# Start-up waits of the Tensor and Vector engines, the PE warm-up length, and the unroll of the softmax unit loop on the Tensor engine

A Trainium2 kernel in raw Bass, reviewed for correctness before it was run.

## The reference

~~~python
import numpy as np
import jax
import jax.numpy as jnp
def _softmax(x, axis=-1):
    return jax.nn.softmax(x, axis=axis)
def _gelu(x):
    return jax.nn.gelu(x, approximate=True)
def _silu(x):
    return jax.nn.silu(x)
def _sigmoid(x):
    return jax.nn.sigmoid(x)
def _layernorm(x, axis=-1, eps=1e-05):
    m = jnp.mean(x, axis=axis, keepdims=True)
    v = jnp.var(x, axis=axis, keepdims=True)
    return (x - m) / jnp.sqrt(v + eps)
def _scatter_add(tgt, idx, src, axis=0):
    return tgt.at[idx].add(src)
def _segment_sum(src, seg, n):
    return jax.ops.segment_sum(src, seg, n)
kernel_name = 'mk_macaron_d2_jaxref_r8_a8c8f8'
def setup_inputs(seed: int=0):
    np.random.seed(seed)
    _w = jnp.asarray
    def _L0_attn_setup():
        import jax, jax.numpy as jnp
        import numpy as np
        B, N, D = (2, 1024, 128)
        H = 16
        HD = D // H
        EPS = 1e-06
        def _feature_map(a):
            return jax.nn.elu(a) + 1.0
        key = jax.random.key(seed)
        ks = jax.random.split(key, 5)
        scale = 1.0 / np.sqrt(D)
        return {'x': jax.random.normal(ks[0], (B, N, D), dtype=jnp.float32), 'Wq': jax.random.normal(ks[1], (D, D), dtype=jnp.float32) * scale, 'Wk': jax.random.normal(ks[2], (D, D), dtype=jnp.float32) * scale, 'Wv': jax.random.normal(ks[3], (D, D), dtype=jnp.float32) * scale, 'Wo': jax.random.normal(ks[4], (D, D), dtype=jnp.float32) * scale}
    _L0_attn_in = _L0_attn_setup()
    def _L0_ffn_setup():
        import jax, jax.numpy as jnp
        import numpy as np
        B, T, D, E, TOP_K = (4, 512, 128, 8, 2)
        CAPACITY_FACTOR = 1.5
        key = jax.random.key(seed)
        k1, k2, k3 = jax.random.split(key, 3)
        x = jax.random.normal(k1, (B, T, D), dtype=jnp.float32)
        Wr = jax.random.normal(k2, (E, D), dtype=jnp.float32) * 0.02
        We = jax.random.normal(k3, (E, D, D), dtype=jnp.float32) * 0.02
        return {'x': x, 'Wr': Wr, 'We': We}
    _L0_ffn_in = _L0_ffn_setup()
    def _L1_attn_setup():
        import jax, jax.numpy as jnp
        import numpy as np
        import math
        D_MODEL = 128
        NUM_HEADS = 16
        D_K = D_MODEL // NUM_HEADS
        B, S = (2, 256)
        def _linear_weight(key, out_f, in_f):
            return jax.random.normal(key, (out_f, in_f), jnp.float32) * math.sqrt(2.0 / in_f)
        key = jax.random.key(seed)
        ks = jax.random.split(key, 5)
        x = jax.random.normal(ks[0], (B, S, D_MODEL), jnp.float32)
        return {'x': x, 'Wq': _linear_weight(ks[1], D_MODEL, D_MODEL), 'bq': jnp.zeros((D_MODEL,), jnp.float32), 'Wk': _linear_weight(ks[2], D_MODEL, D_MODEL), 'bk': jnp.zeros((D_MODEL,), jnp.float32), 'Wv': _linear_weight(ks[3], D_MODEL, D_MODEL), 'bv': jnp.zeros((D_MODEL,), jnp.float32), 'Wo': _linear_weight(ks[4], D_MODEL, D_MODEL), 'bo': jnp.zeros((D_MODEL,), jnp.float32)}
    _L1_attn_in = _L1_attn_setup()
    def _L1_ffn_setup():
        import jax, jax.numpy as jnp
        import numpy as np
        B, S, D, E, H = (4, 256, 128, 8, 512)
        key = jax.random.key(seed)
        ks = jax.random.split(key, 7)
        scale_d = 1.0 / np.sqrt(D)
        scale_h = 1.0 / np.sqrt(H)
        return {'x': jax.random.normal(ks[0], (B, S, D), dtype=jnp.float32), 'Wr': jax.random.uniform(ks[1], (D, E), jnp.float32, -scale_d, scale_d), 'br': jnp.zeros((E,), jnp.float32), 'W1': jax.random.uniform(ks[2], (E, D, H), jnp.float32, -scale_d, scale_d), 'b1': jax.random.uniform(ks[3], (E, H), jnp.float32, -scale_d, scale_d), 'W2': jax.random.uniform(ks[4], (E, H, D), jnp.float32, -scale_h, scale_h), 'b2': jax.random.uniform(ks[5], (E, D), jnp.float32, -scale_h, scale_h)}
    _L1_ffn_in = _L1_ffn_setup()
    _d = {'L0_attn_x': _L0_attn_in['x'], 'L0_attn_Wq': _L0_attn_in['Wq'], 'L0_attn_Wk': _L0_attn_in['Wk'], 'L0_attn_Wv': _L0_attn_in['Wv'], 'L0_attn_Wo': _L0_attn_in['Wo'], 'L0_ffn_Wr': _L0_ffn_in['Wr'], 'L0_ffn_We': _L0_ffn_in['We'], 'L1_attn_Wq': _L1_attn_in['Wq'], 'L1_attn_bq': _L1_attn_in['bq'], 'L1_attn_Wk': _L1_attn_in['Wk'], 'L1_attn_bk': _L1_attn_in['bk'], 'L1_attn_Wv': _L1_attn_in['Wv'], 'L1_attn_bv': _L1_attn_in['bv'], 'L1_attn_Wo': _L1_attn_in['Wo'], 'L1_attn_bo': _L1_attn_in['bo'], 'L1_ffn_Wr': _L1_ffn_in['Wr'], 'L1_ffn_br': _L1_ffn_in['br'], 'L1_ffn_W1': _L1_ffn_in['W1'], 'L1_ffn_b1': _L1_ffn_in['b1'], 'L1_ffn_W2': _L1_ffn_in['W2'], 'L1_ffn_b2': _L1_ffn_in['b2']}
    _x0 = _d['L0_attn_x']
    _d['L0_attn_x'] = jax.random.normal(jax.random.fold_in(jax.random.key(seed), 1), (1, 2048, 128), dtype=_x0.dtype)
    del _x0
    return _d
def reference(L0_attn_x, L0_attn_Wq, L0_attn_Wk, L0_attn_Wv, L0_attn_Wo, L0_ffn_Wr, L0_ffn_We, L1_attn_Wq, L1_attn_bq, L1_attn_Wk, L1_attn_bk, L1_attn_Wv, L1_attn_bv, L1_attn_Wo, L1_attn_bo, L1_ffn_Wr, L1_ffn_br, L1_ffn_W1, L1_ffn_b1, L1_ffn_W2, L1_ffn_b2):
    def _L0_attn_ref(x, Wq, Wk, Wv, Wo):
        import jax, jax.numpy as jnp
        import numpy as np
        B, N, D = (2, 1024, 128)
        H = 16
        HD = D // H
        EPS = 1e-06
        def _feature_map(a):
            return jax.nn.elu(a) + 1.0
        b, n, d = x.shape
        q = _feature_map((x @ Wq.T).reshape(b, n, H, HD))
        k = _feature_map((x @ Wk.T).reshape(b, n, H, HD))
        v = (x @ Wv.T).reshape(b, n, H, HD)
        kv = jnp.einsum('bnhd,bnhm->bhdm', k, v)
        k_sum = k.sum(axis=1)
        numerator = jnp.einsum('bnhd,bhdm->bnhm', q, kv)
        denominator = jnp.einsum('bnhd,bhd->bnh', q, k_sum)[..., None]
        out = numerator / (denominator + EPS)
        out = out.reshape(b, n, d)
        return out @ Wo.T
    def _L0_ffn_ref(x, Wr, We):
        import jax, jax.numpy as jnp
        import numpy as np
        B, T, D, E, TOP_K = (4, 512, 128, 8, 2)
        CAPACITY_FACTOR = 1.5
        Bb, Tt, Dd = x.shape
        Ee = Wr.shape[0]
        K = TOP_K
        C = int(Tt * K / Ee * CAPACITY_FACTOR) + 1
        logits = jnp.einsum('btd,ed->bte', x, Wr)
        top_vals, top_idx = jax.lax.top_k(logits, K)
        w = jax.nn.softmax(top_vals, axis=-1)
        flat_e = top_idx.reshape(Bb, Tt * K)
        oh = jax.nn.one_hot(flat_e, Ee, dtype=jnp.int32)
        pos_all = jnp.cumsum(oh, axis=1) - oh
        pos = jnp.take_along_axis(pos_all, flat_e[..., None], axis=-1)[..., 0]
        keep = pos < C
        b_idx = jnp.arange(Bb, dtype=jnp.int32)[:, None]
        dst = (b_idx * Ee + flat_e) * C + pos
        dst = jnp.where(keep, dst, Bb * Ee * C).reshape(-1)
        x_rep = jnp.repeat(x, K, axis=1).reshape(-1, Dd)
        buf = jnp.zeros((Bb * Ee * C, Dd), dtype=x.dtype).at[dst].add(x_rep, mode='drop')
        expert_in = buf.reshape(Bb, Ee, C, Dd)
        expert_out = jnp.einsum('becd,edf->becf', expert_in, We)
        gathered = jnp.take(expert_out.reshape(Bb * Ee * C, Dd), dst, axis=0, mode='fill', fill_value=0.0)
        gathered = gathered.reshape(Bb, Tt, K, Dd)
        out = jnp.einsum('btk,btkd->btd', w, gathered)
        return out
    def _L1_attn_ref(x, Wq, bq, Wk, bk, Wv, bv, Wo, bo):
        import jax, jax.numpy as jnp
        import numpy as np
        import math
        D_MODEL = 128
        NUM_HEADS = 16
        D_K = D_MODEL // NUM_HEADS
        B, S = (2, 256)
        def _linear_weight(key, out_f, in_f):
            return jax.random.normal(key, (out_f, in_f), jnp.float32) * math.sqrt(2.0 / in_f)
        b, s, _ = x.shape
        q = jnp.einsum('bsd,ed->bse', x, Wq) + bq
        k = jnp.einsum('bsd,ed->bse', x, Wk) + bk
        v = jnp.einsum('bsd,ed->bse', x, Wv) + bv
        q = q.reshape(b, s, NUM_HEADS, D_K).transpose(0, 2, 1, 3)
        k = k.reshape(b, s, NUM_HEADS, D_K).transpose(0, 2, 1, 3)
        v = v.reshape(b, s, NUM_HEADS, D_K).transpose(0, 2, 1, 3)
        scores = jnp.einsum('bhqd,bhkd->bhqk', q, k) / math.sqrt(D_K)
        attn = jax.nn.softmax(scores, axis=-1)
        out = jnp.einsum('bhqk,bhkd->bhqd', attn, v)
        out = out.transpose(0, 2, 1, 3).reshape(b, s, D_MODEL)
        return jnp.einsum('bsd,ed->bse', out, Wo) + bo
    def _L1_ffn_ref(x, Wr, br, W1, b1, W2, b2):
        import jax, jax.numpy as jnp
        import numpy as np
        B, S, D, E, H = (4, 256, 128, 8, 512)
        route_logits = jnp.einsum('bsd,de->bse', x, Wr) + br
        routing_weights = jax.nn.softmax(route_logits, axis=-1)
        selected_expert = jnp.argmax(routing_weights, axis=-1)
        num_experts = W1.shape[0]
        out = jnp.zeros_like(x)
        for e in range(num_experts):
            h = jax.nn.gelu(jnp.einsum('bsd,dh->bsh', x, W1[e]) + b1[e], approximate=False)
            y = jnp.einsum('bsh,hd->bsd', h, W2[e]) + b2[e]
            out = jnp.where((selected_expert == e)[..., None], y, out)
        return out
    x = L0_attn_x
    x = x + 0.5 * _L0_ffn_ref(_layernorm(x, axis=-1), L0_ffn_Wr, L0_ffn_We)
    x = x + _L0_attn_ref(_layernorm(x, axis=-1), L0_attn_Wq, L0_attn_Wk, L0_attn_Wv, L0_attn_Wo)
    x = x + 0.5 * _L0_ffn_ref(_layernorm(x, axis=-1), L0_ffn_Wr, L0_ffn_We)
    x = x + 0.5 * _L1_ffn_ref(_layernorm(x, axis=-1), L1_ffn_Wr, L1_ffn_br, L1_ffn_W1, L1_ffn_b1, L1_ffn_W2, L1_ffn_b2)
    x = x + _L1_attn_ref(_layernorm(x, axis=-1), L1_attn_Wq, L1_attn_bq, L1_attn_Wk, L1_attn_bk, L1_attn_Wv, L1_attn_bv, L1_attn_Wo, L1_attn_bo)
    x = x + 0.5 * _L1_ffn_ref(_layernorm(x, axis=-1), L1_ffn_Wr, L1_ffn_br, L1_ffn_W1, L1_ffn_b1, L1_ffn_W2, L1_ffn_b2)
    return x
_drawn_inputs = setup_inputs
def setup_inputs(seed=0):
    import zlib
    import numpy as np
    out = dict(_drawn_inputs(seed))
    spreads = {'L1_attn_bq': (0.0, 0.1),
     'L1_attn_bk': (0.0, 0.8),
     'L1_attn_bv': (0.0, 0.1),
     'L1_attn_bo': (0.0, 0.1),
     'L1_ffn_br': (0.0, 0.1)}
    factors = {'L1_ffn_b1': 2.881}
    for name, (base, spread) in spreads.items():
        noise = np.random.default_rng([zlib.crc32(name.encode()), seed]).standard_normal(out[name].shape)
        drawn = base * np.exp(spread * noise) if base else spread * noise
        out[name] = jnp.asarray(drawn.astype(out[name].dtype))
    for name, factor in factors.items():
        out[name] = (out[name] * factor).astype(out[name].dtype)
    return out
~~~

## The kernel before

This version passed the check below.

Parts that the change does not touch are left out, as marked.

~~~python
from contextlib import ExitStack
import concourse.bass as bass
from concourse import mybir
F32 = mybir.dt.float32
BF16 = mybir.dt.bfloat16
I32 = mybir.dt.int32
U32 = mybir.dt.uint32
ALU = mybir.AluOpType
ACT = mybir.ActivationFunctionType
AX = mybir.AxisListType
P = 128
D = 128
N = 2048
T = N // P
BANK = 512
NC = N // BANK
TC = BANK // P
NORM_SPLIT = 10
EPS = 1e-5
E = 8
CAP = int(N * 2 / E * 1.5) + 1
BIG = 3.0e38
LA_EPS = 1e-6
H = 16
HD = D // H
HID = 512
HC = HID // P
ROW = D + 1
TOKENS_KEPT = 8
W1_COLS = HID + HC
NT = N // P + E
SCALE = float(HD) ** -0.5
LAYERS = ["top2", "linear", "top2", "top1", "softmax", "top1"]
GH = 4
UNITS = (H // GH) * NC
TERMS = 9
KROWS = TERMS * HD
KFULL = KROWS + 2
PAD_FROM = KROWS // 32 * 32
KEY_TILES = N // P
STEPS = KEY_TILES * GH
RING = 8
SLOTS = GH * TC * 2
FIRST_AHEAD = 4
AHEAD = 8
def macaron(nc, x_in, wq0, wk0, wv0, wo0, wr0, we0, wq1, bq1, wk1, bk1, wv1, bv1, wo1, bo1,
            wr1, br1, w11, b11, w21, b21, out):
    with ExitStack() as ctx:
        def sb(name, shape, dt=F32):
            return ctx.enter_context(nc.sbuf_tensor(name, shape, dt))
        def sem(name):
            return ctx.enter_context(nc.semaphore(name))
        X = sb("X", [P, N])
        XN = sb("XN", [P, N])
        XT = sb("XT", [P, N])
# ... lines 56 to 61 left out
        QKV_BIAS = sb("QKV_BIAS", [P, 3])
# ... lines 63 to 87 left out
        probs = sb("probs", [P, RING * BANK])
        osb = sb("osb", [P, UNITS * BANK])
        VCUR = sb("VCUR", [P, 2 * KEY_TILES * GH * 32])
        blank_rows = osb[:, 0:NT * ROW].rearrange("p (j r) -> p j r", r=ROW)
        VALL = XN
        psum = ctx.enter_context(nc.psum_tensor("psum", [P, 8 * BANK], F32))
        def bank(b, n=1):
            return psum[:, b * BANK:(b + n) * BANK]
        sorted_in = {k: nc.dram_tensor(f"sorted_in{k}", [NT * P, ROW], F32, kind="Internal").ap()
                     for k, kind in enumerate(LAYERS) if kind == "top1"}
        y_dram = nc.dram_tensor("y_rows", [N + NT * P, D], F32, kind="Internal").ap()
        q_dram = nc.dram_tensor("q_parts", [H, 3, HD, N], BF16, kind="Internal").ap()
        k_dram = nc.dram_tensor("k_parts", [3, D, N], BF16, kind="Internal").ap()
# ... lines 101 to 106 left out
        x_loaded = [sem(f"x_loaded{c}") for c in range(NC)]
        consts_done = sem("consts_done")
        w_router = sem("w_router")
        w_top2 = sem("w_top2")
# ... lines 111 to 117 left out
        CONSTS = 24
        stats_done, moments, var_ready, std_ready, normed, turned, xt_ready = (
            sem(n) for n in ("stats_done", "moments", "var_ready", "std_ready", "normed", "turned", "xt_ready"))
        offset_ready, normed_too = sem("offset_ready"), sem("normed_too")
        MOMENTS = 7
# ... lines 123 to 147 left out
        S = [layer_sems(k, kind) for k, kind in enumerate(LAYERS)]
        def wait_x(eng, k, t):
# ... lines 150 to 155 left out
            elif S[k - 1]["kind"] == "top1":
                eng.wait_ge(S[k - 1]["added"], 3 * (t // 4) + min(t % 4 + 1, 3))
                if t >= 3:
                    eng.wait_ge(S[k - 1]["pool_steps"], 1 + (t + 1) // 4)
            else:
                eng.wait_ge(S[k - 1]["added"], t // TC + 1)
        ROWS_AT = 2 * N
# ... lines 163 to 166 left out
        def norm_vector(vec, s):
# ... lines 168 to 170 left out
            for t in range(T):
                wait_x(vec, s["k"], t)
                nc.vector.bn_stats(st[:, t, :], X[:, t * P:(t + 1) * P]).then_inc(stats_done, 1)
            vec.wait_ge(stats_done, s["k"] * T + T)
            nc.vector.tensor_tensor(mean_sum, mean_even, mean_odd, ALU.add).then_inc(moments, 1)
            nc.vector.tensor_tensor(mean_dif, mean_even, mean_odd, ALU.subtract).then_inc(moments, 1)
            nc.vector.tensor_tensor(m2, m2_even, m2_odd, ALU.add).then_inc(moments, 1)
            vec.wait_ge(moments, s["k"] * MOMENTS + 2)
            nc.vector.tensor_tensor(dif2, mean_dif, mean_dif, ALU.mult).then_inc(moments, 1)
            nc.vector.tensor_scalar(mean, mean_sum, 0.5, None, ALU.mult).then_inc(moments, 1)
            vec.wait_ge(moments, s["k"] * MOMENTS + 4)
            nc.vector.scalar_tensor_tensor(out=dvar, in0=dif2, scalar=D / 4, in1=m2, op0=ALU.mult,
                                           op1=ALU.add).then_inc(moments, 1)
            vec.wait_ge(moments, s["k"] * MOMENTS + 6)
            nc.vector.tensor_scalar(var, dvar, 1.0 / D, EPS, ALU.mult, ALU.add).then_inc(var_ready, 1)
            vec.wait_ge(std_ready, s["k"] + 1)
            nc.vector.reciprocal(rstd, std).then_inc(moments, 1)
            vec.wait_ge(moments, s["k"] * MOMENTS + 7)
            nc.vector.scalar_tensor_tensor(out=offset, in0=mean, scalar=-1.0, in1=rstd, op0=ALU.mult,
                                           op1=ALU.mult).then_inc(offset_ready, 1)
            for t in range(NORM_SPLIT):
                nc.vector.tensor_scalar(xn_tile(s, t), X[:, t * P:(t + 1) * P], mean[:, t:t + 1],
                                        rstd[:, t:t + 1], ALU.subtract, ALU.mult).then_inc(normed, 1)
        def norm_scalar(act, s):
            act.wait_ge(var_ready, s["k"] + 1)
            nc.scalar.activation(col(7), col(6), ACT.Sqrt).then_inc(std_ready, 1)
            rstd, offset = col(8), col(9)
            act.wait_ge(offset_ready, s["k"] + 1)
            for t in range(NORM_SPLIT, T):
                nc.scalar.activation(xn_tile(s, t), X[:, t * P:(t + 1) * P], ACT.Identity,
                                     bias=offset[:, t:t + 1], scale=rstd[:, t:t + 1]).then_inc(normed_too, 1)
            for c in range(NC):
                act.wait_ge(turned, s["k"] * NC + c + 1)
                nc.scalar.activation(XT[:, c * BANK:(c + 1) * BANK], bank(c), ACT.Copy).then_inc(xt_ready, 1)
        def warm_up(n):
            for _ in range(n):
                nc.tensor.matmul(bank(0), ones[:, :], ones[:, :].unsqueeze(1).broadcast_to([P, BANK // P, P]),
                                 start=True, stop=True)
        def norm_tensor(pe, s):
            pe.wait_ge(consts_done, CONSTS)
            pe.wait_ge(stats_done, s["k"] * T + T - 3)
            warm_up(8)
            for c in range(NC):
                wait_normed(pe, s, TC * (c + 1))
                for i in range(TC):
                    t = c * TC + i
                    mm = nc.tensor.transpose(psum[:, t * P:(t + 1) * P], xn_tile(s, t), ident[:, :])
                mm.then_inc(turned, 1)
        LG = bank(6)[:, 0:T * E]
        RANK = bank(7)[:, 0:(T + 1) * E]
        def logits_tensor(pe, s, w):
            if w is WR0:
                pe.wait_ge(w_router, 16)
            else:
                pe.wait_ge(w_top1, 16 * 5)
            for t in range(T):
                pe.wait_ge(xt_ready, s["k"] * NC + t // TC + 1)
                mm = nc.tensor.matmul(LG[:, t * E:(t + 1) * E], XT[:, t * P:(t + 1) * P], w[:, :],
                                      start=True, stop=True)
            mm.then_inc(s["logits_ready"], 1)
        def ranks_tensor(pe, s):
            pe.wait_ge(s["mask_ready"], 1)
            nc.tensor.matmul(RANK, upper[:, :], mask[:, :], start=True, stop=False)
            for d in range(1, T + 1):
                mm = nc.tensor.matmul(RANK[:, d * E:], ones[:, :], mask[:, 0:(T + 1 - d) * E],
                                      start=False, stop=(d == T))
            mm.then_inc(s["ranks_ready"], 1)
        def pick(vec, s, n, logits, largest, one_hot, work, work_max):
            nc.vector.tensor_reduce(largest, logits, AX.X, ALU.max).then_inc(s["routing"], 1)
            vec.wait_ge(s["routing"], n + 1)
            nc.vector.tensor_tensor(work, logits, over_experts(largest), ALU.is_equal).then_inc(s["routing"], 1)
            vec.wait_ge(s["routing"], n + 2)
            nc.vector.tensor_tensor(work, work, desc[:, :].rearrange("p (t e) -> p t e", e=E),
                                    ALU.mult).then_inc(s["routing"], 1)
            vec.wait_ge(s["routing"], n + 3)
            nc.vector.tensor_reduce(work_max, work, AX.X, ALU.max).then_inc(s["routing"], 1)
            vec.wait_ge(s["routing"], n + 4)
            nc.vector.tensor_tensor(one_hot, work, over_experts(work_max), ALU.is_equal).then_inc(s["routing"], 1)
            vec.wait_ge(s["routing"], n + 5)
            return n + 5
        ADD_ORDER = [(e, 2) for e in range(E // 2)]
        for e in range(E // 2):
            ADD_ORDER += [(e + E // 2, 2), (e, 3)]
        ADD_ORDER += [(e, 3) for e in range(E // 2, E)]
        def top2_tensor(pe, s):
            norm_tensor(pe, s)
            logits_tensor(pe, s, WR0)
            pe.wait_ge(w_top2, 16)
            def experts(t):
                u = t % 4
                if t >= 4 and u < 2:
                    pe.wait_ge(s["weighted"], E * (2 * (t // 4 - 1) + u + 1))
                if t >= 4 and u >= 2:
                    pe.wait_ge(s["added"], 16 * (t // 4 - 1) + ADD_ORDER.index((E - 1, u)) + 1)
                for half in range(2):
                    mm = nc.tensor.matmul(bank(2 * u + half), XT[:, t * P:(t + 1) * P],
                                          WE0[:, half * BANK:(half + 1) * BANK], start=True, stop=True)
                mm.then_inc(s["y_ready"], 1)
            pe.wait_ge(xt_ready, s["k"] * NC + NC)
            for t in range(2):
                experts(t)
            ranks_tensor(pe, s)
# ... lines 273 to 276 left out
        def top2_vector(vec, s):
# ... lines 278 to 308 left out
            vec.wait_ge(s["gate_ready"], 1)
            with vec.Fori(0, T // 4) as i:
                for e, u in ADD_ORDER:
                    if e == 0:
                        vec.wait_ge(s["y_ready"], i * 4 + (u + 1))
                    else:
                        vec.wait_ge(s["added"], i * 16 + (ADD_ORDER.index((e - 1, u)) + 1))
                    x_tile = X[:, bass.ds(i * (4 * P) + u * P, P)]
# ... lines 317 to 322 left out
        def top2_scalar(act, s):
# ... lines 324 to 326 left out
            act.wait_ge(s["gate_ready"], 1)
            with act.Fori(0, T // 4) as i:
                for u in (0, 1):
                    act.wait_ge(s["y_ready"], i * 4 + (u + 1))
# ... lines 331 to 335 left out
        def top2_gpsimd(pool, s):
            with pool.Fori(0, T // 4) as i:
                step = 0
                for experts in (4, 2, 1):
                    for u in (0, 1):
                        if experts == 4:
                            pool.wait_ge(s["weighted"], i * (2 * E) + E * (u + 1))
                        else:
                            pool.wait_ge(s["added_too"], i * 8 + (step - 1))
                        to = weighted_at(i, u, 0, experts)
# ... lines 346 to 353 left out
        QF = arena[:, 0:N]
        KF = arena[:, N:2 * N]
        VF = arena[:, 2 * N:2 * N + T * (D + 1)].rearrange("p (t d) -> p t d", d=D + 1)
        la = 3 * N + 64
        QNEG = arena[:, la:la + 2 * BANK]
        KNEG = arena[:, la + 2 * BANK:la + 4 * BANK]
        KV = arena[:, la + 4 * BANK:la + 4 * BANK + D + H]
        DEN = arena[:, la + 5 * BANK:la + 5 * BANK + 2 * TC * H]
        ON = arena[:, la + 6 * BANK:la + 8 * BANK]
        ONT = arena[:, la + 8 * BANK:la + 10 * BANK]
# ... lines 364 to 371 left out
        def linear_tensor(pe, s):
            norm_tensor(pe, s)
            pe.wait_ge(w_linear, 16 * 4)
            for c in range(NC):
                pe.wait_ge(xt_ready, s["k"] * NC + c + 1)
                nc.tensor.matmul(q_bank(c), WQKV0[:, 0:D], XT[:, c * BANK:(c + 1) * BANK],
                                 start=True, stop=True).then_inc(s["q_raw"], 1)
                for pair in range(2):
                    n = 2 * c + pair
# ... lines 381 to 383 left out
                    for i in range(2):
                        t = 2 * n + i
                        mm = nc.tensor.matmul(kv_bank(n)[:, i * 2 * D:(i + 1) * 2 * D],
                                              XT[:, t * P:(t + 1) * P], WQKV0[:, D:3 * D],
                                              start=True, stop=True)
                    mm.then_inc(s["kv_raw"], 1)
            pe.wait_ge(s["q_done"], 1)
# ... lines 391 to 397 left out
            def numerators(c):
                if c >= 2:
                    pe.wait_ge(s["o_ready"], 2 * (c - 1))
                for i in range(TC):
                    t = c * TC + i
                    at = (i % 2) * (D + H)
                    mm = nc.tensor.matmul(bank(1 + 2 * (c % 2) + i // 2)[:, at:at + D + H], QF[:, t * P:(t + 1) * P],
                                          KV, start=True, stop=True)
                mm.then_inc(s["num_ready"], 1)
            def turn(c):
# ... lines 408 to 414 left out
            def project(c):
# ... lines 416 to 418 left out
                for i in range(TC):
                    at = (c % 2) * BANK + i * P
                    mm = nc.tensor.matmul(bank(6 + c % 2)[:, i * D:(i + 1) * D], ONT[:, at:at + P],
                                          WO0[:, :], start=True, stop=True)
                mm.then_inc(s["out_ready"], 1)
            pe.wait_ge(s["kv_blocks"], 2)
# ... lines 425 to 433 left out
        def linear_vector(vec, s):
# ... lines 435 to 463 left out
            vec.wait_ge(s["kv_sum"], 1)
            vec.wait_ge(consts_done, CONSTS)
            nc.vector.tensor_tensor(KV[:, 0:D], bank(4)[:, 0:D], block_diag[:, :], ALU.mult).then_inc(s["kv_blocks"], 1)
            nc.vector.tensor_scalar(KV[:, D:].unsqueeze(2), block_diag[:, :].rearrange("p (h d) -> p h d", d=HD)[:, :, 0:1],
# ... lines 468 to 512 left out
        XS_IN = [arena[:, o + u * ROW:o + (u + 1) * ROW] for u in range(4)]
        o += 4 * ROW
        XS = [arena[:, o + u * P:o + (u + 1) * P] for u in range(2)]
        o += 2 * P
        YS = [arena[:, o + u * D:o + (u + 1) * D] for u in range(4)]
        HB = [probs[:, u * HID:(u + 1) * HID] for u in range(2)]
        HG = [probs[:, (2 + u) * HID:(3 + u) * HID] for u in range(2)]
# ... lines 520 to 523 left out
        YG = XT
        def sorted_steps(eng, step):
            for j in range(6):
                step(j, j % 4, True, j)
            with eng.Fori(0, (NT - 8) // 4) as i:
                for j in range(6, 10):
                    step(i * 4 + j, j % 4, False, None)
# ... lines 531 to 580 left out
        def top1_vector(vec, s):
# ... lines 582 to 623 left out
            def rows_out(j, v):
                nc.vector.tensor_copy(XS[v % 2], bank(v % 2)[:, 0:P]).then_inc(s["xs_ready"], 1)
                at = slice(j % TOKENS_KEPT, j % TOKENS_KEPT + 1) if isinstance(j, int) else bass.ds(j & (TOKENS_KEPT - 1), 1)
                nc.vector.tensor_copy(slot_token[:, at], XS_IN[v][:, D:]).then_inc(s["tokens_ready"], 1)
            def step(j, u, static, at):
# ... lines 629 to 660 left out
        def add_outputs(eng, engine, s, first, added):
            for c in range(NC):
                eng.wait_ge(y_in[c], 16 * nth_top1(s))
                for i in (0, 1, 2) if first == 0 else (3,):
                    t = c * TC + i
                    x_tile = X[:, t * P:(t + 1) * P]
# ... lines 667 to 695 left out
        def top1_gpsimd(pool, s):
            pool.wait_ge(stats_done, (s["k"] + 1) * T)
            rows = arena[:, ROWS_AT:ROWS_AT + T * ROW].rearrange("p (t r) -> p t r", r=ROW)
            nc.gpsimd.tensor_copy(rows[:, :, D:], row_no[:, 0:T].unsqueeze(2)).then_inc(s["pool_steps"], 1)
# ... lines 700 to 713 left out
        def top1_sync(sp, s):
# ... lines 715 to 719 left out
            for u in range(4):
                sp.dma_start(XS_IN[u], rows[u * P:(u + 1) * P, :]).then_inc(xs_in[u], 16)
            with sp.Fori(1, NT // 4) as i:
                for u in range(4):
                    sp.wait_ge(s["t1_done"], i * 4 + (u - 3))
# ... lines 725 to 732 left out
        GCOLS = GH * 2 * N
        QS = arena[:, 0:GCOLS // 2].bitcast(BF16)
        KS = arena[:, GCOLS // 2:GCOLS].bitcast(BF16)
        PARTS = [osb[:, i * 3 * N // 2:(i + 1) * 3 * N // 2].bitcast(BF16) for i in range(2)]
        REST = probs
        vcur = VCUR[:, :].rearrange("p (b t h c) -> p b t h c", b=2, t=KEY_TILES, h=GH)
        VHALF = KEY_TILES * GH * 32
# ... lines 740 to 743 left out
        AO = XN
        AOT = XT
# ... lines 746 to 763 left out
        def cols_from(rows, at, n):
            return rows[:, at:at + n] if isinstance(at, int) else rows[:, bass.ds(at, n)]
        def turn_on_tensor(pe, s, u, more):
            pe.wait_ge(s["max_ready"], u + 1)
# ... lines 768 to 770 left out
        HEAD_IN = 16 * (3 + 1)
        REST_IN = 16 * (NC - 1) * GH
        GROUP_IN = 16 * (3 + NC) * GH
        def group_in(u):
            return (u >> 2) * GROUP_IN + REST_IN
        def max_matmuls(pe, s, u, slot):
# ... lines 777 to 779 left out
            for part in range(2):
                if part == 0:
# ... lines 782 to 785 left out
                    if slot >= 2 or not first:
                        pe.wait_ge(s["max_read"], u * SLOTS + (slot - 1))
                    if slot == (0 if second else 2) and not first:
                        pe.wait_ge(s["shift_split"], u)
                mm = nc.tensor.matmul(bank(3 + 2 * (slot % 2) + part),
                                      cols(QS, KROWS, head * BANK + tile * P, q_at(u), P),
                                      cols(KS, KROWS, head * 2 * N + (2 * half + part) * BANK, k_at(u), BANK),
                                      start=True, stop=True)
                if part == 1:
                    mm.then_inc(s["max_raw"], 1)
                yield
        OUT_STEPS = GH + 1
# ... lines 798 to 814 left out
        def project_chunk(pe, s, c):
# ... lines 816 to 818 left out
            for i in range(TC):
                t = c * TC + i
                mm = nc.tensor.matmul(bank(6)[:, i * D:(i + 1) * D], AOT[:, t * P:(t + 1) * P],
                                      WO1[:, :], start=True, stop=True)
            mm.then_inc(s["out_ready"], 1)
        def output_step(pe, s, at):
# ... lines 825 to 831 left out
        def softmax_tensor(pe, s):
            norm_tensor(pe, s)
            pe.wait_ge(w_softmax, 16 * 8)
            for i, side in enumerate((1, 0)):
                for c in range(NC):
# ... lines 837 to 841 left out
                    nc.tensor.matmul(bank(4 + n % 2), WQKV1[:, side * D:(side + 1) * D],
                                     XT[:, c * BANK:(c + 1) * BANK], start=True, stop=True).then_inc(s["proj_raw"], 1)
            for c in range(NC):
                if c >= 2:
                    pe.wait_ge(s["v_all"], c - 1)
                for i in range(TC):
                    t = c * TC + i
                    mm = nc.tensor.matmul(bank(6 + c % 2)[:, i * D:(i + 1) * D], XT[:, t * P:(t + 1) * P],
                                          WQKV1[:, 2 * D:3 * D], start=True, stop=True)
                mm.then_inc(s["v_raw"], 1)
            def scores(n, kt, j):
# ... lines 853 to 859 left out
                nc.tensor.matmul(bank(i % 3),
                                 cols(KS, KFULL, j * 2 * N + kt * P, k_at(n), P),
                                 cols(QS, KFULL, j * BANK, q_at(n), BANK), start=True,
                                 stop=True).then_inc(s["score_ready"], 1)
            def values(n, kt, parity):
                pe.wait_ge(s["exp_done"], n * STEPS + GH * (kt + 1))
# ... lines 866 to 873 left out
                mm.then_inc(s["pv_done"], 1)
            def unit(n, parity, maxima, next_maxima):
                late = AHEAD - FIRST_AHEAD if isinstance(n, int) and n == 0 else 0
                catch_up = (SLOTS - AHEAD) // 2
                for kt in range(KEY_TILES):
# ... lines 879 to 881 left out
                    fill = []
                    for at in range(slot, slots_before(kt + 1)):
                        if maxima and at < SLOTS:
                            fill.append(max_matmuls(pe, s, n + 1, at))
                        if next_maxima and at >= SLOTS:
                            fill.append(max_matmuls(pe, s, n + 2, at - SLOTS))
                    turn = maxima and slot == SLOTS
                    values_after = 1 if turn else GH - 1 if maxima else GH - 2
                    for j in range(GH):
                        scores(n, kt, j)
                        if turn and j == GH - 1:
                            turn_on_tensor(pe, s, n + 1, next_maxima)
                        for part in range(2 * len(fill) * j // GH, 2 * len(fill) * (j + 1) // GH):
                            next(fill[part // 2])
                        if j == values_after:
                            if kt >= 1:
                                values(n, kt - 1, parity)
                            elif not (isinstance(n, int) and n == 0):
                                values(n - 1, KEY_TILES - 1, 1 - parity)
                    if not maxima:
                        output_step(pe, s, kt)
            for half_read in ("part1", "rest1"):
                pe.wait_ge(s[half_read], 2 * NC)
            pe.wait_ge(s["v_all"], NC - 1)
            pe.wait_ge(s["o_bank_free"], 1)
            for slot in range(SLOTS):
                for _ in max_matmuls(pe, s, 0, slot):
                    pass
            turn_on_tensor(pe, s, 0, False)
            for slot in range(FIRST_AHEAD):
                for _ in max_matmuls(pe, s, 1, slot):
                    pass
            unit(0, 0, True, True)
            with pe.Fori(0, UNITS // 2 - 2) as m:
                unit(m * 2 + 1, 1, True, True)
                unit(m * 2 + 2, 0, True, True)
            unit(UNITS - 3, 1, True, True)
            unit(UNITS - 2, 0, True, False)
            pe.wait_ge(s["shift_split"], UNITS)
            pe.wait_ge(s["max_read"], UNITS * SLOTS)
            unit(UNITS - 1, 1, False, False)
            values(UNITS - 1, KEY_TILES - 1, 1)
            for at in range(KEY_TILES, OUT_STEPS * NC + 2):
                output_step(pe, s, at)
        def softmax_vector(vec, s):
            norm_vector(vec, s)
            for n in range(2 * NC + 1):
                if n < 2 * NC:
                    vec.wait_ge(s["part1"], n + 1)
                    if n >= 2:
                        vec.wait_ge(s["part3"], n - 1)
                    nc.vector.scalar_tensor_tensor(out=rest_of(n), in0=bank(4 + n % 2), scalar=bias_of(n),
                                                   in1=parts_of(n)[:, 0, :], op0=ALU.add,
                                                   op1=ALU.subtract).then_inc(s["rest1"], 1)
                if n >= 1:
                    vec.wait_ge(s["part2"], n)
                    nc.vector.tensor_tensor(parts_of(n - 1)[:, 2, :], rest_of(n - 1), parts_of(n - 1)[:, 1, :],
                                            ALU.subtract).then_inc(s["part3"], 1)
            def read_max(u, slot):
                if slot == 0 and not (isinstance(u, int) and u == 0):
                    vec.wait_ge(s["max_ready"], u)
                vec.wait_ge(s["max_raw"], u * SLOTS + (slot + 1))
                nc.vector.tensor_reduce(halves[:, slot:slot + 1], bank(3 + 2 * (slot % 2), 2), AX.X,
                                        ALU.max).then_inc(s["max_read"], 1)
            def join_halves(u):
                vec.wait_ge(s["max_read"], (u + 1) * SLOTS)
                nc.vector.tensor_reduce(minus_max[:, :], halves[:, :].rearrange("p (m h) -> p m h", h=2), AX.X,
                                        ALU.max, negate=True).then_inc(s["max_ready"], 1)
            def split_shift(u):
                vec.wait_ge(s["max_turned"], u + 1)
# ... lines 952 to 955 left out
                nc.vector.tensor_tensor(shift_parts[:, P:2 * P], bank(3)[0:GH * TC, 0:P], shift_parts[:, 0:P],
                                        ALU.subtract).then_inc(s["shift_split"], 1)
            def unit(n, next_maxima):
                for slot in range(AHEAD, SLOTS):
                    read_max(n + 1, slot)
# ... lines 961 to 971 left out
            for slot in range(AHEAD):
                read_max(1, slot)
            with vec.Fori(0, UNITS - 2) as n:
                unit(n, True)
            unit(UNITS - 2, False)
            vec.wait_ge(s["v_cur"], UNITS)
            for c in range(NC):
                if c == 1:
# ... lines 980 to 997 left out
        def softmax_scalar(act, s):
# ... lines 999 to 1009 left out
            for c in range(NC):
                act.wait_ge(s["v_raw"], c + 1)
                nc.scalar.activation(VALL[:, c * BANK:(c + 1) * BANK], bank(6 + c % 2),
                                     ACT.Copy).then_inc(s["v_all"] if c < NC - 1 else s["o_bank_free"], 1)
            def keep_outputs(n):
                act.wait_ge(s["pv_done"], (n + 1) * KEY_TILES)
                to = osb[:, n * BANK:(n + 1) * BANK] if isinstance(n, int) else osb[:, bass.ds(n * BANK, BANK)]
                nc.scalar.activation(to, bank(7), ACT.Copy).then_inc(s["o_bank_free"], 1)
            def unit(n, last):
                first = isinstance(n, int) and n == 0
                for i in range(STEPS):
# ... lines 1021 to 1036 left out
            act.wait_ge(s["part3"], 2 * NC)
            unit(0, False)
            with act.Fori(1, UNITS - 1) as n:
                unit(n, False)
            unit(UNITS - 1, True)
            keep_outputs(UNITS - 1)
            heads_out(NC - 1)
        def softmax_pads(pool, s):
            for before in S[:s["k"]]:
                if before["kind"] == "linear":
                    pool.wait_ge(before["added"], NC)
            pool.wait_ge(consts_done, CONSTS)
            nc.gpsimd.memset(KS[PAD_FROM:KFULL, :], 1.0).then_inc(s["pads_done"], 1)
            pool.wait_ge(s["pads_done"], 1)
# ... lines 1051 to 1053 left out
        def softmax_gpsimd(pool, s):
# ... lines 1055 to 1061 left out
            for t in range(T):
                x_tile = X[:, t * P:(t + 1) * P]
                nc.gpsimd.tensor_tensor(x_tile, x_tile, BO1[:, :], ALU.add).then_inc(s["bo_added"], 1)
            with pool.Fori(0, UNITS - 2) as n:
                pool.wait_ge(s["pv_done"], (n + 1) * KEY_TILES)
                source = VALL[:, :].rearrange("p (t c) -> p t c", t=T)[:, :, bass.ds((((n + 2) >> 2) & 3) * (GH * HD), GH * HD)]
# ... lines 1068 to 1070 left out
        def softmax_sync(sp, s):
            def parts_out(n):
# ... lines 1073 to 1075 left out
                if n < NC:
                    sp.dma_start(k_dram.rearrange("a f n -> f a n")[:, :, c * BANK:(c + 1) * BANK],
                                 parts_of(n)).then_inc(s["parts_out"], 16)
                else:
                    for a in range(3):
                        sp.dma_start(q_dram[:, a, :, c * BANK:(c + 1) * BANK],
# ... lines 1082 to 1120 left out
            load_heads(1, (2, 3))
            with sp.Fori(2, GH + 1) as u:
                put_shift(u, u)
            for g in range(2, H // GH):
# ... lines 1125 to 1129 left out
                for u in range((g - 1) * NC + 2, g * NC + 1):
                    put_shift(u, u % 8)
            for u in range(UNITS - 3, UNITS):
                put_shift(u, u % 8)
        tensor_of = {"top2": top2_tensor, "linear": linear_tensor, "top1": top1_tensor, "softmax": softmax_tensor}
# ... lines 1135 to 1174 left out
        def _(pool):
            nc.gpsimd.memset(ident[:, :], 0.0).then_inc(consts_done, 1)
            nc.gpsimd.memset(upper[:, :], 1.0).then_inc(consts_done, 1)
            nc.gpsimd.memset(ones[:, :], 1.0).then_inc(consts_done, 1)
            nc.gpsimd.memset(block_diag[:, :], 1.0).then_inc(consts_done, 1)
            nc.gpsimd.memset(ones8[:, :], 1.0).then_inc(consts_done, 1)
            nc.gpsimd.memset(mask[:, T * E:], 0.0).then_inc(consts_done, 1)
            for e in range(E):
                nc.gpsimd.memset(desc[:, :].rearrange("p (t e) -> p t e", e=E)[:, :, e:e + 1],
                                 float(E - e)).then_inc(consts_done, 1)
            pool.wait_ge(consts_done, 14)
            nc.gpsimd.affine_select(out=ident[:, :], in_=ident[:, :], compare_op=ALU.not_equal, fill=1.0, base=0,
                                    pattern=[[-1, P]], channel_multiplier=1).then_inc(consts_done, 1)
            nc.gpsimd.affine_select(out=upper[:, :], in_=upper[:, :], compare_op=ALU.is_gt, fill=0.0, base=0,
                                    pattern=[[1, P]], channel_multiplier=-1).then_inc(consts_done, 1)
            blocks = block_diag[:, :].rearrange("p (h d) -> p h d", d=HD)
            nc.gpsimd.affine_select(out=blocks, in_=blocks, compare_op=ALU.is_ge, fill=0.0, base=0,
                                    pattern=[[-HD, H], [0, HD]], channel_multiplier=1).then_inc(consts_done, 1)
            pool.wait_ge(consts_done, 17)
            nc.gpsimd.affine_select(out=blocks, in_=blocks, compare_op=ALU.is_ge, fill=0.0, base=HD - 1,
                                    pattern=[[HD, H], [0, HD]], channel_multiplier=-1).then_inc(consts_done, 1)
            iota_a = route[:, 0:E * T].bitcast(I32)
            iota_b = plan_big[:, :].bitcast(I32)
            nc.gpsimd.iota(iota_a.rearrange("p (e j) -> p e j", e=E), [[0, E], [P, T]], base=0,
                           channel_multiplier=0).then_inc(consts_done, 1)
            nc.gpsimd.iota(iota_b.rearrange("p (j e) -> p j e", e=E), [[1, NT], [0, E]], base=0,
                           channel_multiplier=0).then_inc(consts_done, 1)
            iota_c = route[:, E * T:E * T + T + NT].bitcast(I32)
            nc.gpsimd.iota(iota_c, [[P, T + NT]], base=0, channel_multiplier=1).then_inc(consts_done, 1)
            pool.wait_ge(consts_done, 21)
            nc.gpsimd.tensor_copy(steps128[:, :], iota_a).then_inc(consts_done, 1)
            nc.gpsimd.tensor_copy(tile_no[:, :], iota_b).then_inc(consts_done, 1)
            nc.gpsimd.tensor_copy(row_no[:, :], iota_c).then_inc(consts_done, 1)
            pool.wait_ge(consts_done, CONSTS)
            nc.gpsimd.memset(blank_rows, 0.0).then_inc(blank_rows_ready, 1)
            pool.wait_ge(blank_rows_ready, 1)
            nc.gpsimd.tensor_copy(blank_rows[:, :, D:], row_no[:, T:].unsqueeze(2)).then_inc(blank_rows_ready, 1)
            for s in S:
                for later in S[s["k"]:]:
                    linears = [b["k"] for b in S[:later["k"]] if b["kind"] == "linear"]
                    if later["kind"] == "softmax" and s["k"] == max(linears, default=-1) + 1:
                        softmax_pads(pool, later)
                if s["kind"] == "top2":
                    top2_gpsimd(pool, s)
                if s["kind"] == "top1":
                    top1_gpsimd(pool, s)
                if s["kind"] == "softmax":
                    softmax_gpsimd(pool, s)
        @block.tensor
        def _(pe):
            for s in S:
                tensor_of[s["kind"]](pe, s)
        @block.vector
        def _(vec):
            vec.wait_ge(consts_done, CONSTS)
            for s in S:
                vector_of[s["kind"]](vec, s)
        @block.scalar
        def _(act):
            for s in S:
                scalar_of[s["kind"]](act, s)
def kernel(L0_attn_x, L0_attn_Wq, L0_attn_Wk, L0_attn_Wv, L0_attn_Wo, L0_ffn_Wr, L0_ffn_We, L1_attn_Wq,
           L1_attn_bq, L1_attn_Wk, L1_attn_bk, L1_attn_Wv, L1_attn_bv, L1_attn_Wo, L1_attn_bo, L1_ffn_Wr,
           L1_ffn_br, L1_ffn_W1, L1_ffn_b1, L1_ffn_W2, L1_ffn_b2):
    import numpy as np
    import concourse.bacc as bacc
    from concourse.bass_utils import run_bass_kernel_spmd
    def a(x):
        return np.ascontiguousarray(x)
    def turned(x):
        return np.ascontiguousarray(np.asarray(x).T)
    def row(x):
        return np.ascontiguousarray(x).reshape(-1)
    def column(x):
        return np.ascontiguousarray(x).reshape(-1, 1)
    arrays = {
        "x_in": a(L0_attn_x),
        "wq0": turned(L0_attn_Wq), "wk0": turned(L0_attn_Wk), "wv0": turned(L0_attn_Wv), "wo0": turned(L0_attn_Wo),
        "wr0": turned(L0_ffn_Wr), "we0": a(L0_ffn_We),
        "wq1": turned(L1_attn_Wq), "bq1": column(L1_attn_bq), "wk1": turned(L1_attn_Wk), "bk1": column(L1_attn_bk),
        "wv1": turned(L1_attn_Wv), "bv1": column(L1_attn_bv), "wo1": turned(L1_attn_Wo), "bo1": row(L1_attn_bo),
        "wr1": a(L1_ffn_Wr), "br1": row(L1_ffn_br), "w11": a(L1_ffn_W1), "b11": np.ascontiguousarray(np.asarray(L1_ffn_b1).reshape(E * HC, P).T),
        "w21": a(L1_ffn_W2), "b21": row(L1_ffn_b2),
    }
    nc = bacc.Bacc("TRN2", target_bir_lowering=False, num_devices=1)
    args = [nc.dram_tensor(name, v.shape, mybir.dt.from_np(v.dtype), kind="ExternalInput").ap()
            for name, v in arrays.items()]
    out = nc.dram_tensor("out", (1, N, D), F32, kind="ExternalOutput").ap()
# ... lines 1263 to 1266 left out
~~~

## The change

The change lets the first layer start sooner. The Vector engine begins the layer-norm statistics as soon as `X` arrives instead of waiting for GpSimd's constants, and the wait moves to `pick`, where `desc` is first needed. The Tensor engine no longer waits for layer-0 statistics before warming up, and it runs 13 warm-up matmuls instead of 8 to cover the longer gap. In softmax attention the Tensor engine's dynamic loop handles four units per trip instead of two, so fewer back-edges are paid.

~~~diff
--- before.py
+++ after.py
@@ -207,10 +207,11 @@
                 nc.tensor.matmul(bank(0), ones[:, :], ones[:, :].unsqueeze(1).broadcast_to([P, BANK // P, P]),
                                  start=True, stop=True)
         def norm_tensor(pe, s):
             pe.wait_ge(consts_done, CONSTS)
-            pe.wait_ge(stats_done, s["k"] * T + T - 3)
-            warm_up(8)
+            if s["k"] > 0:
+                pe.wait_ge(stats_done, s["k"] * T + T - 3)
+            warm_up(8 if s["k"] > 0 else 13)
             for c in range(NC):
                 wait_normed(pe, s, TC * (c + 1))
                 for i in range(TC):
                     t = c * TC + i
@@ -235,8 +236,9 @@
                 mm = nc.tensor.matmul(RANK[:, d * E:], ones[:, :], mask[:, 0:(T + 1 - d) * E],
                                       start=False, stop=(d == T))
             mm.then_inc(s["ranks_ready"], 1)
         def pick(vec, s, n, logits, largest, one_hot, work, work_max):
+            vec.wait_ge(consts_done, CONSTS)
             nc.vector.tensor_reduce(largest, logits, AX.X, ALU.max).then_inc(s["routing"], 1)
             vec.wait_ge(s["routing"], n + 1)
             nc.vector.tensor_tensor(work, logits, over_experts(largest), ALU.is_equal).then_inc(s["routing"], 1)
             vec.wait_ge(s["routing"], n + 2)
@@ -911,11 +913,11 @@
             for slot in range(FIRST_AHEAD):
                 for _ in max_matmuls(pe, s, 1, slot):
                     pass
             unit(0, 0, True, True)
-            with pe.Fori(0, UNITS // 2 - 2) as m:
-                unit(m * 2 + 1, 1, True, True)
-                unit(m * 2 + 2, 0, True, True)
+            with pe.Fori(0, UNITS // 4 - 1) as m:
+                for u in range(1, 5):
+                    unit(m * 4 + u, u % 2, True, True)
             unit(UNITS - 3, 1, True, True)
             unit(UNITS - 2, 0, True, False)
             pe.wait_ge(s["shift_split"], UNITS)
             pe.wait_ge(s["max_read"], UNITS * SLOTS)
@@ -1225,9 +1227,8 @@
             for s in S:
                 tensor_of[s["kind"]](pe, s)
         @block.vector
         def _(vec):
-            vec.wait_ge(consts_done, CONSTS)
             for s in S:
                 vector_of[s["kind"]](vec, s)
         @block.scalar
         def _(act):
~~~

## The check

The check is the build for the chip, then a run in the instruction-level simulator with its race detector on. The run must end, and the outputs must be finite and agree with the reference within bounds. The ways it can end:

A. it passes
B. a data race: two accesses to the same memory (SBUF, PSUM or DRAM) that nothing orders, a PSUM bank conflict among them
C. a semaphore race: a wait that different increments can meet, or an increment or clear that is not ordered with a wait and can change what the wait sees
D. deadlock or hang: instructions wait on each other for ever, whether the build finds the cycle, the simulator stops, or the run times out
E. NaN or inf turns up in an output or on the way
F. wrong values: finite, but they differ from the reference by more than the check allows
G. a read of memory that was never written or still holds another tile's data, or an access out of bounds
H. the build refuses the kernel: no space, an operand or instruction that the hardware rules do not allow, or a check of the builder such as low-precision accumulation
I. the chip stops the program with an error

## The review, before the run

**Vector engine without the opening wait (highest risk).** `vec.wait_ge(consts_done, CONSTS)` used to precede everything on this engine. Only layer 0 before routing is newly exposed, which is `norm_vector`.
- That code reads `X` behind `wait_x`. It writes `st`, the `col(...)` columns and `xn_tile`, and reads no constant.
- GpSimd meanwhile writes `ident`, `upper`, `ones`, `block_diag`, `ones8`, `mask[:, T * E:]`, `desc`, `steps128`, `tile_no` and `row_no`. It also uses scratch in `route[:, 0:E * T]`, `plan_big` and `route[:, E * T:E * T + T + NT]`, 168 columns of `route` in all.
- A race needs `st` or `col` to lie inside `route` or `plan_big`. Their declarations are not shown. Both names suggest routing scratch, while `col(6)` to `col(9)` are per-tile norm columns used in every layer. This is the place that deserves the least trust.

**Vector engine after the norm.** Layer-0 logits come from `logits_tensor`. The PE reaches it only after `pe.wait_ge(consts_done, CONSTS)` in `norm_tensor`, so `logits_ready` already carries the order with the constants. `pick` adds a direct wait before any access to `desc` or the work buffers. Later users of `steps128`, `tile_no` and `block_diag` follow that in program order, and `linear_vector` keeps its own wait.

**Other engines.** In layer 0, ScalarE's `norm_scalar` reads `col(6)`, `col(8)`, `col(9)`, `X` and PSUM, none of them constants. `top2_scalar` waits on `gate_ready`, which follows `pick`. No visible path took its order with the constants from the deleted line alone.

**Count of `consts_done`.** Six memsets plus eight for `desc` give 14. Three selects give 17, one more 18, three iotas 21 and three copies 24, which equals `CONSTS`. Repeating `wait_ge(consts_done, CONSTS)` in each `pick` is harmless, because the semaphore only rises and has one incrementing engine.

**PE start at k = 0.** `warm_up(13)` reads `ones` after the constants wait and writes `bank(0)`, which no one else has touched yet. The transposes into banks 0 to 3 follow on the same engine, and the Trainium skill's page "TensorE: Matmul & The Clock Gate" says matmuls start and complete in program order. ScalarE reads `bank(c)` only after `turned`.
- The dropped `stats_done` wait protected no data, since each transpose group has `wait_normed(pe, s, TC * (c + 1))`.
- For k > 0 the wait and the 8 warm-ups are unchanged, so the reuse of bank 0 between layers is as before.

**Unit loop.** `UNITS` is 4 × 4 = 16.
- Before: `Fori(0, 6)` with units 2m+1 and 2m+2 covers 1 to 12.
- After: `Fori(0, 3)` with units 4m+1 to 4m+4 covers 1–4, 5–8 and 9–12. Units 13, 14 and 15 still follow statically.
- Parity `u % 2` gives 1, 0, 1, 0. It equals the true unit's parity because 4m is even, so `values(n - 1, KEY_TILES - 1, 1 - parity)` still selects the other half of `VCUR`.
- `n` stays symbolic inside the loop, so the `isinstance(n, int) and n == 0` branches behave as before. `group_in(u)` uses `u >> 2` of the actual unit.
- The emitted sequence per unit is identical, so the increments of `score_ready`, `max_raw` and `pv_done` keep their totals. The Vector, ScalarE, GpSimd and sync loops need no change.
- Score banks come from `i % 3` and the visible calls pass only `n`, `kt` and `j`. The new local `u` shadows nothing visible, and `max_matmuls` takes its own `u`.

**Build.** The body doubles in length. Address and wait expressions remain linear or shift/mask forms in `m`, already accepted in the two-unit form. Register pressure could grow only if values stay live across units, which is a small risk.

**Numerics.** No arithmetic, dtype or shape changes, and the warm-up results are overwritten by the transposes.

Chances: A 88%, B 5%, C 1%, D 1%, E 0.5%, F 1%, G 0.5%, H 2.5%, I 0.5%.

Forecast: A.

## The result

The version passed the check.

## Which parts matter

Each of these was run through the same check:

- the change without its part at lines 211 to 212 (from `pe.wait_ge(stats_done, s["k"] * T + T - 3)`) of the kernel before: passed the check
- the change without its part at lines 239 to 239 (from `nc.vector.tensor_reduce(largest, logits, AX.X, ALU.max).then_inc(s["ro`) of the kernel before: passed the check
- the change without its part at lines 1229 to 1229 (from `vec.wait_ge(consts_done, CONSTS)`) of the kernel before: passed the check

## Why

The version passed with the race detector on, so the detector found nothing unordered in what the run exercised. Three more runs, each with one part left out, also passed. As far as this check shows, none of those three parts is needed by another to stay correct.

**The Vector engine's start.** Without its opening wait, the printed code in which the engine newly overlaps GpSimd's setup is layer 0's `norm_vector`; the start of `top2_vector` up to its routing is on lines left out.
- Its visible instructions read `X` behind `wait_x(vec, s["k"], t)` and their own norm columns. None reads `ident`, `upper`, `desc` or another constant.
- The declarations of the statistics tile and of `route` and `plan_big`, which GpSimd uses as iota scratch, are left out. The pass speaks against an overlap between them; no printed line proves there is none.
- Had the two shared bytes, the moved wait would have come too late to order the norm's writes against the iotas (not run).

**The wait in `pick`.** It comes before `pick` accesses `largest`, `work` and `desc`. The run without it, with the opening wait also gone, passed, so the check does not depend on it.
- The reason visible in the code is a chain. `norm_tensor` opens with `pe.wait_ge(consts_done, CONSTS)`, and the logits follow on the same engine and end in `mm.then_inc(s["logits_ready"], 1)`.
- The Vector-side wait on that semaphore is not on a printed line.
- The count is exact: 14 memsets, 4 selects, 3 iotas and 3 copies make 24. A wait for fewer could have let a reader pass before the last copies, which write `steps128`, `tile_no` and `row_no` (not run).

**The PE's start.** At `k == 0` the dropped wait asked for 13 statistics. It guarded no operand of the warm-up, which reads `ones` and writes `bank(0)`.
- No earlier layer uses bank 0 then, and the transposes still wait through `wait_normed(pe, s, TC * (c + 1))`.
- The run that kept the old wait and 8 matmuls passed too, so this part concerns timing.
- The guard `if s["k"] > 0` has a purpose. In a `top2` layer `bank(0)` and `bank(1)` hold the tiles with `t % 4 == 0`, the last being tile 12. Thirteen statistics reach tile 12, so after a `top2` layer the kept wait should follow the addition of the last tile that used bank 0; the branch of `wait_x` that would show it is left out.
- Dropping the wait in every layer could let a warm-up matmul write bank 0 while the previous layer's result is still being read there (not run).

**The softmax loop.** `UNITS` is 16.
- The old loop made 6 trips of 2 units. The new one makes 3 trips of 4: units 1–4, 5–8 and 9–12. Units 13, 14 and 15 follow in both versions.
- Since `4m` is even, `u % 2` is the parity of the unit itself, as in the old pair 1, 0. `1 - parity` therefore still names the previous unit.
- Each unit emits the same instructions in the same order, so the counts that the other engines' loops wait on are unchanged.
- A bound of `UNITS // 4` would run units 13 to 16 as a fourth trip and then 13 to 15 again. `values` for unit 16 would wait for `exp_done` of at least 16 × 64 + 4, beyond 16 units of 64 steps, so a hang would be likely (not run).
- No run leaves this part out. All four passing runs contain it.

The evidence does not settle whether the change is faster, nor whether 13 warm-up matmuls is a good number.

## On a chip

The pass does not show that the chip gains anything. The Trainium skill's page "TensorE: Matmul & The Clock Gate" says the PE clock is released by about 3.4 µs of activity in a free-running window and throttles again after an idle one, so whether 13 warm-up matmuls bridge layer 0's gap is open. Nothing shown measures the longer loop body on a chip.

## The review in hindsight

The forecast was right. The step that decided it was asking what the deleted `vec.wait_ge(consts_done, CONSTS)` had been ordering, then finding the same order elsewhere: "`logits_ready` already carries the order with the constants." The run without the wait in `pick` bears this out, since the check passed with neither wait on the Vector engine's way to routing.

Listing the loop's units with numbers, 1–12 both before and after, and checking parity against the unit itself closed the risk in the loop.

One point is weaker. The overlap of the norm columns with `route` and `plan_big` was judged unlikely because "Both names suggest routing scratch", which rests on names; the declarations are on lines left out, and the 5% on B was a fair price for that. For k > 0 the review rests on the wait being unchanged from a version that passed, which is enough; why 13 statistics are waited for (they reach tile 12, the last that uses bank 0 in a `top2` layer) did not have to be worked out.

## What to carry to other kernels

When a wait at the head of an engine's program is removed or moved, list what that engine touches before the next point that carries the same order, including scratch that the other engine borrows, and look for a chain through a third engine. Here the run without the replacement wait passed this check, which fits the chain through the PE; that chain does not cover what the engine touches before it, in the norm.
When a dynamic loop is unrolled further, write out the unit numbers of every trip and the peeled units after it, and check that any parity or slot index still follows the unit itself.
